# A change to a kernel

A Trainium2 kernel in raw Bass. Each change is traced through the code before it is run; then its result is given, and at the end why.

## The inputs

From the reference program:

~~~python
kernel_name = 'mk_conv_attn_hybrid_d4_conv_nhwc256_r2_5c16b1'
~~~

The reference program's inputs, by name, type and shape:

~~~text
x: float32 [1, 32, 32, 128]
L0_conv_qkv_w: float32 [384, 128]
L0_conv_qkv_b: float32 [384]
L0_conv_proj_w: float32 [128, 128]
L0_conv_proj_b: float32 [128]
L0_conv_rpb: float32 [8, 13, 13]
L1_conv_wq_proj: float32 [128, 128]
L1_conv_bq_proj: float32 [128]
L1_conv_wk_proj: float32 [128, 128]
L1_conv_bk_proj: float32 [128]
L1_conv_wv_proj: float32 [128, 128]
L1_conv_bv_proj: float32 [128]
L1_conv_wq_a: float32 [128, 128]
L1_conv_bq_a: float32 [128]
L1_conv_wk_a: float32 [128, 128]
L1_conv_bk_a: float32 [128]
L1_conv_wv_a: float32 [128, 128]
L1_conv_bv_a: float32 [128]
L1_conv_wo_a: float32 [128, 128]
L1_conv_bo_a: float32 [128]
L1_conv_conv_w: float32 [5, 5, 128, 128]
L1_conv_conv_b: float32 [128]
L1_conv_ln1_g: float32 [128]
L1_conv_ln1_b: float32 [128]
L1_conv_ln2_g: float32 [128]
L1_conv_ln2_b: float32 [128]
L2_attn_Wqkv: float32 [128, 384]
L2_attn_Wproj: float32 [128, 128]
L2_attn_bproj: float32 [128]
L2_ffn_Wr: float32 [128, 8]
L2_ffn_br: float32 [8]
L2_ffn_ln_g: float32 [8, 128]
L2_ffn_ln_b: float32 [8, 128]
L2_ffn_W1: float32 [8, 128, 512]
L2_ffn_b1: float32 [8, 512]
L2_ffn_W2: float32 [8, 512, 128]
L2_ffn_b2: float32 [8, 128]
L3_attn_W_q: float32 [128, 64]
L3_attn_W_k: float32 [128, 64]
L3_attn_W_v: float32 [128, 64]
L3_attn_W_o: float32 [64, 128]
L3_attn_b_o: float32 [128]
L3_ffn_gate_w: float32 [128, 8]
L3_ffn_gate_b: float32 [8]
L3_ffn_w1: float32 [8, 128, 512]
L3_ffn_b1: float32 [8, 512]
L3_ffn_w2: float32 [8, 512, 128]
L3_ffn_b2: float32 [8, 128]
~~~

## The kernel

This version passes the check below. Parts that the changes do not touch are left out, as marked.

~~~python
from contextlib import ExitStack
import concourse.bass as bass
from concourse import mybir
P = 128
IMG = 32
T = IMG * IMG // P
N = T * P
HALF = 512
F32 = mybir.dt.float32
F32R = mybir.dt.float32r
U32 = mybir.dt.uint32
U8 = mybir.dt.uint8
# ... lines 13 to 28 left out
K_COPIES, Q_COPIES = 4, 3
# ... lines 30 to 40 left out
E = 8
FH = 512
FC = FH // P
# ... lines 44 to 54 left out
for _name, _cols in (("n0_q_b", 4), ("n0_k_b", 4), ("n1_q_b", 4), ("n1_k_b", 4), ("L0_conv_proj_b", 1), ("L0_conv_qkv_b", 3),
                     ("L1_conv_bq_proj", 1), ("L1_conv_bk_proj", 1), ("L1_conv_bv_proj", 1),
                     ("L1_conv_conv_b", 1), ("L2_ffn_ln_g", E), ("L2_ffn_ln_b", E), ("L2_ffn_b1", E * FC),
                     ("L3_ffn_b1", E * FC), ("L3_ffn_b2", E)):
    VEC[_name] = (sum(c for _, c in VEC.values()), _cols)
NVEC = sum(c for _, c in VEC.values())
ROWVEC = ["L0_conv_v_b", "L1_conv_bv_a", "L1_conv_bo_a", "L1_conv_ln1_g", "L1_conv_ln1_b", "L1_conv_ln2_g",
          "L1_conv_ln2_b", "L2_attn_bproj", "L3_attn_b_o"]
NROW = len(ROWVEC) * P + 2 * E
# ... lines 64 to 75 stand in the diff
    "pool_made": [("kvpad_zero", 1), ("kv_high", 1), ("xb2_ready", 2),
                  ("xb3_ready", 2)],
    "stack_ps": [("n0_st_ps", 16), ("n1_st_ps", 16)],
    "stack_rounded": [("n0_xh", 16), ("n1_xh", 16)],
    "stacked": [("n0_st", 16), ("n1_st", 16)],
# ... lines 81 to 93 left out
    "turned_output": [("n0_oT", T), ("n1_oT", T), ("n2_oT", T), ("n3_oT", 4)],
    "projected_ps": [("n0_proj", T), ("n1_proj", T), ("n2_proj", T), ("n3_proj", T)],
    "residual_added": [("n0_add", T), ("n1_add", T), ("n2_add", T), ("n3_add", T)],
}
for _kind, _count in (("lg_ps", 2), ("lg", 1), ("ex", 1)):
# ... lines 99 to 105 stand in the diff
KINDS["attention_T"] = [("na_T", 2), ("nc_T", 2)]
PLACE = {name: (kind, sum(c for _, c in names[:i])) for kind, names in KINDS.items() for i, (name, _) in enumerate(names)}
class Chain:
    def __init__(self, eng, sem):
        self.eng, self.sem, self.n = eng, sem, 0
# ... lines 111 to 114 left out
def build(nc, A, out):
    with ExitStack() as ctx:
# ... lines 117 to 119 left out
        def sb(name, shape, dt=F32):
            return ctx.enter_context(nc.sbuf_tensor(name, shape, dt))
        sems = {}
        def S(name):
            name = PLACE.get(name, (name, 0))[0]
            if name not in sems:
                sems[name] = ctx.enter_context(nc.semaphore(name))
            return sems[name]
        def at(name, k):
            return S(name), PLACE.get(name, (name, 0))[1] + k
        ps = ctx.enter_context(nc.psum_tensor("ps", [P, 8, HALF], F32))
# ... lines 131 to 166 left out
        cT = sb("cT", [P, N])
# ... lines 168 to 179 left out
        bK = tabs[:, 2 * N:3 * N].rearrange("p (t c) -> p t c", t=T)
        cK = tabs[:, 3 * N:4 * N].rearrange("p (t c) -> p t c", t=T)
# ... lines 182 to 184 left out
        nT = sb("nT", [P, N])
# ... lines 186 to 188 left out
        bT = sb("bT", [P, N])
# ... lines 190 to 192 left out
        oT = sb("oT", [P, N])
        aK = sb("aK", [P, T, P])
# ... lines 195 to 217 left out
        pS = arena[:, 0:4 * HALF].rearrange("p (a k) -> p a k", a=4)
        pT = sb("pT", [P, 8, HALF])
# ... lines 220 to 223 left out
        mv = sb("mv", [P, 3, T, 2])
# ... lines 225 to 229 left out
        ve = sb("ve", [P, 3, T])
        rstd = sb("rstd", [P, 3, T])
# ... lines 232 to 235 left out
        lg = sb("lg", [P, T, E])
        lm = sb("lm", [P, T])
        ex = sb("ex", [P, T, E])
        rank = sb("rank", [P, T, E])
# ... lines 240 to 245 stand in the diff
        lmask = sb("lmask", [P, T], U8)
        nanm = sb("nanm", [P, T, P], U8)
# ... lines 248 to 253 stand in the diff
        places = cflat[:, 0:SLOTS]
        placecol = cflat[:, SLOTS:SLOTS + SC]
        placeoff = cflat[:, SLOTS + SC:SLOTS + SC + E]
        w3qk = cflat[:, 25 * P - 4 * U:25 * P].rearrange("p (a r u) -> p a r u", a=2, r=2)
# ... lines 258 to 261 left out
        slotrow = bT
# ... lines 263 to 266 left out
        def hid3(e):
            k = 2 * SLOTS + FC * CAP * (e % 2)
            return arena[:, k:k + FC * CAP].rearrange("p (c n) -> p c n", c=FC)
        def hot(t):
            return krf[:, SLOTS * (t % 2):SLOTS * (t % 2) + SLOTS]
        def hotT(i):
            i %= 6
            return qrf[:, HALF * i:HALF * i + HALF] if i < 4 else krf[:, 2 * SLOTS + HALF * (i - 4):2 * SLOTS + HALF * (i - 3)]
        out_v = out.rearrange("a (t r) w c -> (r w) (a t) c", t=T)
        def row(name):
            k = ROWVEC.index(name) * P
            return rows[:, k:k + P]
        def col(name, i=0):
            k = VEC[name][0] + i
            return vcols[:, k:k + 1]
        def halves(t):
            return t[:, 0:HALF], t[:, HALF:N]
# ... lines 284 to 302 left out
        def hid(e):
            return arena[:, 4096 * (e % 2):4096 * (e % 2) + 4096].rearrange("p (c n) -> p c n", c=FC)
# ... lines 305 to 311 left out
        def _(sp):
# ... lines 313 to 326 left out
            for e in range(E):
                sp.wait_ge(*at("m2_w_high", e + 1))
                sp.wait_ge(*at("m2_w_low", e + 1))
# ... lines 330 to 332 left out
            for i in range(2):
                sp.wait_ge(*at(f"y_ready_{i}", 1))
                sp.dma_start(out_v[:, 4 * i:4 * i + 4, :], aK[:, 4 * i:4 * i + 4, :]).then_inc(S("y_out"), 16)
            sp.wait_ge(*at("y_out", 2 * 16))
        @block.gpsimd
        def _(pool):
# ... lines 339 to 357 left out
            def root(name, i, src, dst, n):
                pool.wait_ge(*at(f"{name}_var", i + 1))
                pool.tensor_tensor(dst, src, nhalf[:, 0:n], ALU.pow).then_inc(S(f"{name}_root"), 1)
                pool.wait_ge(*at(f"{name}_root", i + 1))
            def token_root(name, i):
                k = NORMS.index(name) % 3
                root(name, i, ve[:, k, 4 * i:4 * i + 4], rstd[:, k, 4 * i:4 * i + 4], 4)
            def token_roots(name):
                token_root(name, 0)
                token_root(name, 1)
# ... lines 368 to 423 left out
            def split_stacks(name):
                for t in range(T):
# ... lines 426 to 433 left out
                    dst, mask = (qr[:, t % 2], mask2) if name == "n0" else (q1[t % Q_COPIES], mask2n)
                    pool.tensor_tensor(dst.rearrange("p (g a) n -> p g a n", a=2),
                                       qst[:, :, P * t:P * t + P].unsqueeze(2).broadcast_to([P, 4, 2, P]),
                                       mask[:, :].unsqueeze(1).unsqueeze(3).broadcast_to([P, 4, 2, P]),
                                       ALU.mult).then_inc(S(f"{name}_qm"), 1)
                    pool.wait_ge(*at(f"{name}_qm", t + 1))
                    if name == "n1":
# ... lines 441 to 445 left out
                        for j in range(KV):
                            r = pool.value_load(topi[t:t + 1, j:j + 1], min_val=0, max_val=T - 1)
                            pool.tensor_tensor(vfil[:, t % 2, j:j + 1, :], vaug[:, bass.ds(r, 1), :],
                                               ones[:, 0:1].unsqueeze(2).broadcast_to([P, 1, VW]),
                                               ALU.mult).then_inc(S("v_gathered"), 1)
# ... lines 451 to 456 left out
            def split_heads(name, src, mask, nh, scores, tiles=T):
                for t in range(tiles):
# ... lines 459 to 464 left out
                    pool.tensor_tensor(qm[:, t % 2, 0:nh, :],
                                       src[:, P * t:P * t + P].unsqueeze(1).broadcast_to([P, nh, P]),
                                       mask[:, :].unsqueeze(2).broadcast_to([P, nh, P]),
                                       ALU.mult).then_inc(S(f"{name}_qm"), 1)
                    pool.wait_ge(*at(f"{name}_qm", t + 1))
            small_consts()
            pool.tensor_scalar(bv_wide, ones[:, :], col("L1_conv_bv_proj"), 0.0, ALU.mult, ALU.add).then_inc(S("bv_wide"), 1)
            pool.wait_ge(*at("bv_wide", 1))
            pool.tensor_tensor(b_kv[:, :], col("L1_conv_bk_proj"), col("L1_conv_bv_proj"), ALU.add).then_inc(S("kv_fold"), 1)
# ... lines 474 to 481 left out
            pool.tensor_tensor(convw_low[:, :, :], convw[:, :, :], convw_high[:, :, :].bitcast(F32),
                               ALU.subtract).then_inc(S("conv_w_low"), 1)
# ... lines 484 to 491 left out
            for a in range(2):
                pool.tensor_scalar(lowbias[:, 1, a, :], b_fold[:, a, :], islow[:, 2 * a:2 * a + 1], 0.0,
                                   ALU.mult, ALU.add).then_inc(S("low_bias"), 1)
# ... lines 495 to 508 left out
            pool.tensor_tensor(kv_low, kvpad.rearrange("p r w -> p (r w)"), kv_high[:, :].bitcast(F32),
                               ALU.subtract).then_inc(S("kv_low"), 1)
            pool.wait_ge(*at("kv_low", 1))
            split_stacks("n1")
            token_root("ln2", 0)
# ... lines 514 to 516 left out
            token_root("na", 0)
            add_bias(0)
            for name in ("ln1", "ln2", "na"):
                token_root(name, 1)
            split_heads("n2", aT, mask4, NH4, "n2_s")
            def w_high(e):
                if e == 0:
                    pool.wait_ge(*at("fw_in", 32))
                if e >= 2:
                    pool.wait_ge(*at("m2_fc1", 8 * (e - 1)))
# ... lines 527 to 542 stand in the diff
                return pool.iota(dst, pattern, base=0, channel_multiplier=mult, allow_small_or_imprecise_dtypes=True)
            count(places, [[1, SLOTS]], 0).then_inc(S("places_ready"), 1)
            count(placecol, [[P, SC]], 1).then_inc(S("places_ready"), 1)
            count(placeoff, [[CAP, E]], 0).then_inc(S("places_ready"), 1)
            copy(onesr[:, :], ones[:, :]).then_inc(S("places_ready"), 1)
# ... lines 548 to 554 left out
            token_roots("nc")
            for t in range(0, T, 4):
                v = aK[:, t:t + 4, :]
                pool.wait_ge(*at("nc_norm", t + 4))
                link(pool.tensor_tensor(v, v, row("L3_attn_b_o").unsqueeze(1).broadcast_to([P, 4, P]), ALU.add))
                pool.tensor_tensor(v, v, bK[:, t:t + 4, :], ALU.add).then_inc(S("xb3_ready"), 1)
            for i in range(2):
                pool.wait_ge(*at("n3_k", i + 1))
                copy(halves(k_high)[i][0:U], halves(k_stack)[i][0:U].bitcast(F32)).then_inc(S("n3_k_high"), 1)
                pool.wait_ge(*at("n3_k_high", i + 1))
            token_roots("nd")
            pool.wait_ge(*at("nd_norm", T))
            pool.wait_ge(*at("x_high", 1))
            pool.tensor_tensor(xpart[:, 1, :, :], bK[:, :, :], xpart[:, 0, :, :].bitcast(F32), ALU.subtract).then_inc(S("x_low"), 1)
            pool.wait_ge(*at("m3_slot", 1))
            pool.tensor_tensor(slotd, ident[:, :].unsqueeze(1).broadcast_to([P, T, P]),
                               slot[:, :].unsqueeze(2).broadcast_to([P, T, P]), ALU.mult).then_inc(S("slot_diagonal"), 1)
            pool.wait_ge(*at("y_clean", 1))
            pool.tensor_tensor(aK[:, 0:4, :], aK[:, 0:4, :], cK[:, 0:4, :], ALU.add).then_inc(S("y_ready_0"), 1)
        @block.scalar
        def _(act):
            def evac2(dst, banks, ready, done, bias=None):
                for i in range(2):
                    act.wait_ge(*at(ready, i + 1))
                    if bias is None:
                        ins = act.activation(halves(dst)[i], ps[:, banks[i], :], ACT.Copy)
                    else:
                        ins = act.activation(halves(dst)[i], ps[:, banks[i], :], ACT.Identity, bias=bias)
                    ins.then_inc(S(done), 1)
            def turned_half(dst, bank, ready, done, i, rows=P):
                act.wait_ge(*at(ready, i + 1))
                act.activation(halves(dst)[i][0:rows], ps[0:rows, bank + i, :], ACT.Copy).then_inc(S(done), 1)
            def padded_image(i):
# ... lines 588 to 590 left out
                act.activation(kvpad[:, 2 + 16 * i:18 + 16 * i, 2:2 + IMG], ps[:, 6 + i, :].rearrange("p (r w) -> p r w", w=IMG),
                               ACT.Identity, bias=b_kv[:, :]).then_inc(S("kvpad_ready"), 1)
            def stack_highs(name, layer):
                for u in range(16):
# ... lines 595 to 598 left out
                    low = a + layer * a
                    act.activation(pT[:, u % 4, :].bitcast(F32R), ps[:, STACK_BANKS[name][u % 4], :], ACT.Identity,
                                   bias=lowbias[:, layer, a, k:k + 1], scale=islow[:, low:low + 1]).then_inc(S(f"{name}_xh"), 1)
# ... lines 602 to 607 left out
            def evac_pT(name, m, w):
# ... lines 609 to 611 left out
                act.activation(pT[:, m % 8, 0:w], ps[:, 4 + m % 2, 0:w], ACT.Copy).then_inc(S(f"{name}_pta"), 1)
            def o_copy(name, t, bank, rows=P):
                act.wait_ge(*at(f"{name}_ot", t + 1))
                act.activation(oT[0:rows, P * t:P * t + P], ps[0:rows, bank, 0:P], ACT.Copy).then_inc(S(f"{name}_oT"), 1)
            def output_steps(name, s):
                t, r = divmod(s - O_COPY, NH8)
                if r == 0 and 0 <= t < T:
                    act.wait_ge(*at(f"{name}_pv", 2 * t + 2))
                    act.activation(vsb[:, :, :], ps[:, 6 + t % 2, 0:2 * P].rearrange("p (a n) -> p a n", a=2),
                                   ACT.Copy).then_inc(S(f"{name}_vc"), 1)
# ... lines 622 to 625 left out
            for i in range(3):
# ... lines 627 to 629 left out
                act.activation(d, ps[:, i, 0:w].rearrange("p (t h d) -> p t h d", h=NH8, d=HD8), ACT.Copy).then_inc(S("n0_v"), 1)
            def folded(step):
                act.wait_ge(*at("fold_ps", step + 1))
                if step == 0:
                    act.activation(w_turned, ps[:, 3, 0:3 * P].rearrange("p (a c) -> p a c", a=3), ACT.Copy).then_inc(S("fold_turned"), 1)
                    act.activation(b_turned[:, :, :], ps[:, 3, 3 * P:3 * P + 8].rearrange("p (a k) -> p a k", a=2),
                                   ACT.Copy).then_inc(S("fold_turned"), 1)
                else:
                    act.activation(w_fold, ps[:, 3, :].rearrange("p (a c) -> p a c", a=4), ACT.Copy).then_inc(S("fold_made"), 1)
            for s in range(HEADS + N0_V + 17):
                n = s - N0_EXP
                if 0 <= n < HEADS:
# ... lines 642 to 644 left out
                    act.activation(v, v, ACT.Exp, bias=nmx[:, t, h:h + 1], scale=-1.0).then_inc(S("n0_p"), 1)
# ... lines 646 to 653 left out
            def conv_out(i):
                act.wait_ge(*at("conv_ps", i + 1))
                act.activation(halves(eT)[i], ps[:, 3, :], ACT.Identity, bias=col("L1_conv_conv_b")).then_inc(S("gT_ready"), 1)
            def maxima_rows(f):
                act.wait_ge(*at("n1_mr", f + 1))
                dst = q1[f // 2 % Q_COPIES][Q3:Q3 + 4, 4 * (f % 2):4 * (f % 2) + 4, :].rearrange("p (g a) n -> p g a n", a=2)
                for a in range(2):
                    act.activation(dst[:, :, a, :], ps[Q3:Q3 + 4, 2, 0:P].unsqueeze(1).broadcast_to([4, 2, P]), ACT.Copy,
                                   scale=parity[Q3:Q3 + 4, a:a + 1]).then_inc(S("n1_row"), 1)
            for s in range(HEADS + N1_V + 17):
# ... lines 664 to 672 left out
                if s in CONV_COPY:
                    conv_out(CONV_COPY.index(s))
                output_steps("n1", s - N1_V)
            for i in range(2):
                turned_half(nT, 0, "na_tps", "na_T", i)
                turned_half(bT, 4, "n2_k_ps", "n2_k", i)
            for s in range(T + 6):
                if s < T:
                    for h in range(NH4):
                        act.wait_ge(*at("n2_sr", NH4 * s + h + 1))
                        v = pS[:, s % 4, P * h:P * h + P]
                        act.activation(v, v, ACT.Exp, bias=nmx[:, s, h:h + 1], scale=-1.0).then_inc(S("n2_p"), 1)
# ... lines 685 to 688 left out
                if 0 <= t < T:
# ... lines 690 to 692 left out
                    act.activation(pT[:, t % 4, :], ps[:, 2 + t % 2, :], ACT.Copy).then_inc(S("n2_pta"), 1)
            def router_exp(pre):
                act.wait_ge(*at(f"{pre}_lg", 1))
                act.activation(ex[:, :, :], lg[:, :, :], ACT.Exp).then_inc(S(f"{pre}_ex"), 1)
            def expert_layer(pre, func):
# ... lines 698 to 706 stand in the diff
                act.preload_act_table(func)
                for e in range(E):
                    if 1 <= e < E - 1:
                        x_high(e + 1)
                    for c in range(2 * FC):
# ... lines 712 to 727 stand in the diff
            for i in range(2):
                act.wait_ge(*at("n3_q_ps", i + 1))
                act.activation(halves(q_high)[i], ps[:, 2 + i, :], ACT.Copy, scale=U ** -0.5).then_inc(S("n3_q_high"), 1)
                act.wait_ge(*at("n3_k_ps", i + 1))
                act.activation(halves(k_masked)[i], ps[:, 4 + i, :], ACT.Copy, scale=neglo[:, 0:1]).then_inc(S("n3_k_masked"), 1)
            def maxima_row(i):
                act.wait_ge(*at("n3_row_ps", i + 1))
                act.activation(halves(q_low)[i][U:U + 1], ps[0:1, 7, :], ACT.Copy).then_inc(S("n3_row"), 1)
            def turned_sums(u):
                act.wait_ge(*at("n3_pv", T * (u // 2 + 1)))
                act.activation(oT[0:U + 1, 2 * P * u:2 * P * u + 2 * P], ps[0:U + 1, 6 + u // 2, 2 * P * (u % 2):2 * P * (u % 2) + 2 * P],
                               ACT.Copy).then_inc(S("n3_oT"), 1)
# ... lines 740 to 752 left out
            evac2(nT, (0, 1), "nd_tps", "nd_T")
            act.activation(xpart[:, 0, :, :], bK[:, :, :], ACT.Copy).then_inc(S("x_high"), 1)
            router_exp("m3")
            act.wait_ge(*at("m3_gathered", T))
            for c in (0, 2):
                w = min(HALF, SLOTS - HALF * c)
                act.activation(xg[:, HALF * c:HALF * c + w], ps[:, c, 0:w], ACT.Copy).then_inc(S("m3_xg_act"), 1)
                if c == 0:
                    act.wait_ge(*at("slotrow_ps", 1))
                    act.activation(slotrow[:, :].rearrange("p (a n) -> p a n", a=2), ps[:, 6:8, :],
                                   ACT.Copy).then_inc(S("slotrow"), 1)
            def turned_high(g):
                act.wait_ge(*at("m3_turned_ps", g + 1))
                k0, k1 = TURNS[g]
                act.activation(ypart[:, 0, k0:k1, :], ps[:, 1 + g % 2, 0:P * (k1 - k0)].rearrange("p (k c) -> p k c", c=P),
                               ACT.Copy).then_inc(S("m3_high"), 1)
            for e in range(E):
                for c in range(FC):
# ... lines 771 to 773 left out
                    act.activation(hid3(e)[:, c, :], ps[:, 3 + 2 * (e % 2) + c // 2, CAP * (c % 2):CAP * (c % 2) + CAP],
                                   ACT.Relu, bias=col("L3_ffn_b1", FC * e + c)).then_inc(S("m3_h"), 1)
# ... lines 776 to 780 left out
            for i in range(2):
                act.wait_ge(*at("m3_combined", 15 + 5 * i))
                act.activation(halves(cT)[i], ps[:, 3 + i, :], ACT.Copy).then_inc(S("m3_outT"), 1)
        @block.tensor
        def _(pe):
            def mm(dst, lhsT, rhs, start=True, stop=True):
                return pe.matmul(dst, lhsT, rhs, start=start, stop=stop, skip_group_check=True)
            def warm(n, bank):
                for _ in range(n):
                    mm(ps[:, bank, 0:2 * P], w0[:, 0, :], first[:, 0:2 * P])
            def turn4(bank, srcs, cols=P, rows=P):
                for j, src in enumerate(srcs):
                    ins = pe.transpose(ps[0:rows, bank, cols * j:cols * j + cols], src, ident[0:cols, 0:cols])
                return ins
            def product(ready, banks, w, src, rows=P):
                for i in range(2):
                    mm(ps[0:rows, banks[i], :], w, halves(src)[i]).then_inc(S(ready), 1)
# ... lines 798 to 802 left out
            def tokens_to_channels(ready, banks, src, norm):
                for i in range(2):
                    pe.wait_ge(*at(norm, 4 * i + 4))
                    turn4(banks[i], [src[:, 4 * i + j, :] for j in range(4)]).then_inc(S(ready), 1)
            def group_average(i, bank):
# ... lines 808 to 810 left out
                mm(ps[:, bank, 0:2], gavg[:, :], ge[:, :]).then_inc(S("gn_avg"), 1)
# ... lines 812 to 828 left out
            mm(ps[:, 3, 8:9], w0[:, 3, :], col("L0_conv_qkv_b", 2)).then_inc(S("bias_through"), 1)
# ... lines 830 to 1043 left out
            def channels_half(norm, i):
                pe.wait_ge(*at(f"{norm}_norm", 4 * i + 4))
                turn4(i, [bK[:, 4 * i + j, :] for j in range(4)]).then_inc(S(f"{norm}_tps"), 1)
# ... lines 1047 to 1054 left out
            for i in range(2):
                channels_half("na", i)
                pe.wait_ge(*at("na_T", i + 1))
                mm(ps[:, 2 + i, :], w2a[:, 0:P], halves(nT)[i]).then_inc(S("n2_q_ps"), 1)
                mm(ps[:, 4 + i, :], w2a[:, P:2 * P], halves(nT)[i]).then_inc(S("n2_k_ps"), 1)
# ... lines 1060 to 1063 left out
            for s in range(T + 6):
                if s < T:
# ... lines 1066 to 1068 left out
                    for h in range(NH4):
                        mm(ps[:, s % 2, P * h:P * h + P], qm[:, s % 2, h, :],
                           bT[:, P * s:P * s + P]).then_inc(S("n2_s"), 1)
# ... lines 1072 to 1078 left out
                if 0 <= t < T:
# ... lines 1080 to 1082 left out
                    turn4(2 + t % 2, [pS[:, t % 4, P * h:P * h + P] for h in range(NH4)]).then_inc(S("n2_pt"), 1)
# ... lines 1084 to 1092 left out
                if 0 <= t < T:
# ... lines 1094 to 1096 left out
                    mm(ps[:, 7, 0:P], oT[:, P * t:P * t + P], w2p[:, :]).then_inc(S("n2_proj"), 1)
            def router(pre, k, bank, src, ready, tiles):
                for t in tiles:
                    if t % 4 == 0:
                        pe.wait_ge(*at(ready, t // 4 + 1))
                    ins = mm(ps[:, bank, E * t:E * t + E], src[:, P * t:P * t + P], rout[:, k, :])
                    if t % 4 == 3:
                        ins.then_inc(S(f"{pre}_lg_ps"), 1)
            def experts(pre, x_ready, w_ready):
                def fc2(e):
                    w_ready(e, 1)
                    for t in range(T):
                        bank = 4 + 2 * (e % 2) + t // 4
                        if t % 4 == 0:
                            if e < 2:
                                pe.wait_ge(*at(f"{pre}_b2", 2))
                            else:
                                pe.wait_ge(*at(f"{pre}_acc", T * (e - 2) + t + 4))
                            pe.wait_ge(*at(f"{pre}_h", 2 * FC * (e + 1)))
                        for c in range(FC):
                            ins = mm(ps[:, bank, P * (t % 4):P * (t % 4) + P], hid(e)[:, c, P * t:P * t + P],
                                     fw2[:, e, c, :], start=c == 0, stop=c == FC - 1)
                        if t % 4 == 3:
                            ins.then_inc(S(f"{pre}_fc2"), 1)
                def second_biases():
                    pe.wait_ge(*at("fb2_in", 16))
                    for i in range(2):
                        pe.wait_ge(*at(f"{pre}_cwT", i + 1))
# ... lines 1125 to 1127 left out
                        ins.then_inc(S(f"{pre}_b2_ps"), 1)
                for e in range(E):
                    x_ready(e)
                    w_ready(e, 0)
                    for c in range(2 * FC):
                        g = 2 * FC * e + c
                        if g == 2 * FC + 4:
# ... lines 1135 to 1143 stand in the diff
                        for i in range(2):
                            for j in range(4):
                                ins = pe.transpose(ps[0:E, 4 + i, P * j:P * j + P], cw[:, 4 * i + j, :], ident[:, :])
                            ins.then_inc(S(f"{pre}_cwt_ps"), 1)
# ... lines 1148 to 1164 stand in the diff
            warm(7, 3)
            pe.wait_ge(*at("m2_acc", T * E))
            channels_half("nc", 0)
            warm(4, 3)
            channels_half("nc", 1)
            pe.wait_ge(*at("w3_twice", 1))
            for i in range(2):
                pe.wait_ge(*at("nc_T", i + 1))
                for a, name in enumerate(("n3_q_ps", "n3_k_ps")):
                    mm(ps[:, 2 + 2 * a + i, :], w3qk[:, a, :, :].rearrange("p r u -> p (r u)"), halves(nT)[i]).then_inc(S(name), 1)
            for i in range(2):
                values_half("n3", i, w3q[:, 2, :], U)
            def n3_scores(t):
                if t >= 2:
                    pe.wait_ge(*at("n3_nmx", t - 1))
                for i in range(2):
                    mm(ps[:, 2 * (t % 2) + i, :], q_high[:, P * t:P * t + P], halves(k_stack)[i], stop=False)
                    ins = mm(ps[:, 2 * (t % 2) + i, :], q_low[0:U, P * t:P * t + P], halves(k_stack)[i][0:U], start=False)
# ... lines 1183 to 1190 left out
            def n3_turned_scores(g):
# ... lines 1192 to 1196 left out
                mm(ps[:, 4 + g % 2, :], k_stack[:, P * j:P * j + P], halves(q_high)[i], stop=False)
                mm(ps[:, 4 + g % 2, :], k_high[0:U + 1, P * j:P * j + P], halves(q_low)[i][0:U + 1],
# ... lines 1199 to 1203 left out
            def n3_project(t):
# ... lines 1205 to 1209 left out
                mm(ps[:, t % 4, 0:P + 1], oT[0:U + 1, P * t:P * t + P], w3o[:, :]).then_inc(S("n3_proj"), 1)
# ... lines 1211 to 1245 left out
            pe.wait_ge(*at("x_low", 1))
# ... lines 1247 to 1259 left out
            def m3_fc2(e):
                pe.wait_ge(*at("m3_h", FC * (e + 1)))
# ... lines 1262 to 1266 left out
            def m3_turn(g):
# ... lines 1268 to 1271 left out
                turn4(1 + g % 2, [yT[:, P * k:P * k + P] for k in range(k0, k1)]).then_inc(S("m3_turned_ps"), 1)
            def m3_out_turn(i):
                pe.wait_ge(*at("m3_outT", i + 1))
                turn4(5 + i, [halves(cT)[i][:, P * j:P * j + P] for j in range(4)]).then_inc(S("m3_out_ps"), 1)
# ... lines 1276 to 1289 left out
            for e in range(E):
# ... lines 1291 to 1298 left out
                if e >= 2:
                    pe.wait_ge(*at("m3_h", FC * (e - 1)))
# ... lines 1301 to 1317 left out
        def _(dve):
            link = Chain(dve, S("dve_chain"))
            def group_norm(i, bank, norm):
                if i == 0:
                    for k in range(2):
                        link(dve.bn_stats(st[:, 0, k, :], halves(xT)[k]))
                    link(dve.bn_aggr(mv[:, 0, 0, :], st[:, 0, 0:2, :]))
                else:
                    dve.wait_ge(*at("g1_st", T))
                    link(dve.bn_aggr(mv[:, 0, 0, :], st[:, 0, :, :]))
                link(dve.tensor_copy(ge[:, 0:1], mv[:, 0, 0, 0:1]))
                dve.scalar_tensor_tensor(ge[:, 1:2], mv[:, 0, 0, 0:1], mv[:, 0, 0, 0:1], mv[:, 0, 0, 1:2],
                                         ALU.mult, ALU.add).then_inc(S("gn_stats"), 1)
                dve.wait_ge(*at("gn_avg", i + 1))
                dve.tensor_copy(gm[:, :], ps[:, bank, 0:2]).then_inc(S("gn_read"), 1)
                dve.wait_ge(*at("gn_read", i + 1))
                link(dve.scalar_tensor_tensor(gv[:, :], gm[:, 0:1], gm[:, 0:1], gm[:, 1:2], ALU.mult, ALU.subtract))
                dve.tensor_scalar(gv[:, :], gv[:, :], -1.0, 1e-5, ALU.mult, ALU.add).then_inc(S("g_var"), 1)
                dve.wait_ge(*at("g_root", i + 1))
                for k in range(2):
                    dve.tensor_scalar(halves(nT)[k], halves(xT)[k], gm[:, 0:1], grs[:, :],
                                      ALU.subtract, ALU.mult).then_inc(S(norm), 1)
            def stats_of(name, src, t):
                dve.bn_stats(st[:, NORMS.index(name) % 3, t, :], src[:, t, :]).then_inc(S(f"{name}_norm_st"), 1)
            def mean_of(name, t):
                k = NORMS.index(name) % 3
                dve.wait_ge(*at(f"{name}_norm_st", t + 1))
# ... lines 1345 to 1350 stand in the diff
                k = NORMS.index(name) % 3
# ... lines 1352 to 1357 stand in the diff
                    stats_of(name, src, t)
                for t in range(4 * i, 4 * i + 4):
                    mean_of(name, t)
            def normalise_half(name, src, dst, i):
                for t in range(4 * i, 4 * i + 4):
                    normalise_tile(name, src, dst, t)
# ... lines 1364 to 1366 left out
            def bias_tables(part):
# ... lines 1368 to 1370 left out
                for k, (tab, l0, l1) in enumerate(((tab_i, 0, LR), (tab_t, LR - KW, LR), (tab_b, 0, KW))):
# ... lines 1372 to 1377 left out
            dve.tensor_tensor(proj_b[:, :], ps[:, 3, 8:9], col("L0_conv_proj_b"), ALU.add).then_inc(S("proj_bias"), 1)
# ... lines 1379 to 1385 left out
            def stack_lows(name):
                for v in range(16):
                    if name == "n1" and v == 5:
                        dve.wait_ge(*at("loc_ps", 1))
                        for a, bias in enumerate(("L1_conv_bq_proj", "L1_conv_bk_proj")):
                            dve.tensor_scalar(loc[:, a, :], ps[:, 5, T * a:T * a + T], 1.0 / P, col(bias),
                                              ALU.mult, ALU.add).then_inc(S("loc_ready"), 1)
# ... lines 1393 to 1395 left out
                    dst = qst if v % 2 else kr if name == "n0" else kst
                    dve.wait_ge(*at(f"{name}_xh", v + 1))
                    bias = b_fold[:, 1 - v % 2, g:g + 1] if name == "n1" else col("n0_q_b" if v % 2 else "n0_k_b", g)
                    dve.scalar_tensor_tensor(dst[:, g, HALF * i:HALF * i + HALF], ps[:, STACK_BANKS[name][v % 4], :], bias, pT[:, v % 4, :],
                                             ALU.add, ALU.subtract).then_inc(S(f"{name}_st"), 1)
# ... lines 1401 to 1420 left out
            def normalise(name, t, bank, nh, hd, step=None):
# ... lines 1422 to 1426 left out
                dve.tensor_tensor(oK[:, t % 2, 0:nh * hd].rearrange("p (h d) -> p h d", h=nh), o[:, :, 0:hd],
                                  rs[:, t % 2, 0:nh].unsqueeze(2).broadcast_to([P, nh, hd]),
                                  ALU.mult).then_inc(S(f"{name}_o"), 1)
# ... lines 1430 to 1459 left out
            dve.tensor_reduce(n_mean[:, :], nT[:, :].rearrange("p (t n) -> p t n", t=T), AX.X, ALU.add).then_inc(S("loc_sum"), 1)
            dve.wait_ge(*at("bias_fold", 1))
            stack_lows("n1")
            def residual(ready, done, banks, dst, bias, halves_of=(0, 1)):
                for i in halves_of:
                    dve.wait_ge(*at(ready, i + 1))
                    dve.tensor_tensor(dst[:, 4 * i:4 * i + 4, :], ps[:, banks[i], :].rearrange("p (t c) -> p t c", t=4),
                                      row(bias).unsqueeze(1).broadcast_to([P, 4, P]), ALU.add).then_inc(S(done), 1)
# ... lines 1468 to 1473 left out
            def gain_tile(name, src, gain, t):
                dve.wait_ge(*at(f"{name}_norm_mv", t + 1))
                dve.scalar_tensor_tensor(src[:, t, :], src[:, t, :], mv[:, NORMS.index(name) % 3, t, 0:1], row(gain),
                                         ALU.subtract, ALU.mult).then_inc(S(f"{name}_norm_gain"), 1)
            def add_tile(name, src, plus, t):
                dve.wait_ge(*at(f"{name}_root", t // 4 + 1))
                dve.wait_ge(*at(f"{name}_norm_gain", t + 1))
                dve.scalar_tensor_tensor(plus[:, t, :], src[:, t, :], rstd[:, NORMS.index(name) % 3, t:t + 1], plus[:, t, :],
                                         ALU.mult, ALU.add).then_inc(S(f"{name}_norm"), 1)
# ... lines 1483 to 1512 left out
            for s in range(HEADS + N1_V + 17):
# ... lines 1514 to 1517 left out
                if r == 0 and 0 <= t < T:
                    dve.wait_ge(*at("n1_proj", t + 1))
                    dve.tensor_tensor(bK[:, t, :], ps[:, 6 + t % 2, 0:P], bK[:, t, :], ALU.add).then_inc(S("n1_add"), 1)
# ... lines 1521 to 1541 left out
            def n2_queries(i):
                dve.wait_ge(*at("n2_q_ps", i + 1))
                dve.tensor_scalar(halves(aT)[i], ps[:, 2 + i, :], HD4 ** -0.5, None, ALU.mult).then_inc(S("n2_q"), 1)
# ... lines 1545 to 1552 left out
            for t in range(4, T):
                gain_tile("ln2", cK, "L1_conv_ln2_g", t)
            n2_queries(0)
            for t in range(4, T):
                add_tile("ln2", cK, aK, t)
            half_stats("na", aK, 1, "ln2")
            dve.wait_ge(*at("ones_cols", 3))
            n2_values(0)
            normalise_half("na", aK, bK, 1)
            n2_queries(1)
            n2_values(1)
            for s in range(T + 7):
# ... lines 1565 to 1572 left out
                if 0 <= t < T:
                    dve.wait_ge(*at("n2_add", t + 1))
                    stats_of("nb", aK, t)
# ... lines 1576 to 1580 left out
                if 0 <= t < T:
                    dve.wait_ge(*at("n2_proj", t + 1))
                    dve.wait_ge(*at("xb2_ready", t // 4 + 1))
                    dve.tensor_tensor(aK[:, t, :], ps[:, 7, 0:P], aK[:, t, :], ALU.add).then_inc(S("n2_add"), 1)
                t = s - 6
                if 0 <= t < T:
# ... lines 1587 to 1601 stand in the diff
                dve.wait_ge(*at(f"{pre}_lg", 1))
            tril = tril8[:, :, :].unsqueeze(1).broadcast_to([P, T, E, E])
            def rank_experts():
                li = lg[:, :, :].unsqueeze(3).broadcast_to([P, T, E, E])
                lj = lg[:, :, :].unsqueeze(2).broadcast_to([P, T, E, E])
                link(dve.tensor_tensor(cm2, lj, li, ALU.is_equal))
                link(dve.tensor_tensor(cm2, cm2, tril, ALU.mult))
                link(dve.tensor_tensor(cmp_, lj, li, ALU.is_gt))
                link(dve.tensor_tensor(cmp_, cmp_, cm2, ALU.add))
                link(dve.tensor_reduce(rank[:, :, :], cmp_, AX.X, ALU.add))
# ... lines 1612 to 1621 stand in the diff
                                  ALU.subtract).then_inc(S("m2_w_low"), 1)
            def accumulate(pre, acc):
                for e in range(E):
                    if e + 2 < E:
                        x_low(e + 2)
                        w_low(e + 2)
                    for t in range(T):
                        if t % 4 == 0:
                            dve.wait_ge(*at(f"{pre}_fc2", 2 * e + t // 4 + 1))
                        if e:
                            dve.wait_ge(*at(f"{pre}_acc", T * (e - 1) + t + 1))
                        dve.scalar_tensor_tensor(acc[:, t, :], ps[:, 4 + 2 * (e % 2) + t // 4, P * (t % 4):P * (t % 4) + P],
                                                 cw[:, t, e:e + 1], acc[:, t, :],
                                                 ALU.mult, ALU.add).then_inc(S(f"{pre}_acc"), 1)
                        if e == E - 1 and t % 4 == 3:
                            dve.wait_ge(*at(f"{pre}_acc", T * e + t + 1))
                            for u in range(t - 3, t + 1):
# ... lines 1639 to 1653 stand in the diff
            link(dve.tensor_reduce(sm[:, :], ex[:, :, :], AX.X, ALU.add))
            link(dve.reciprocal(rsm[:, :], sm[:, :]))
            dve.tensor_tensor(cw[:, :, :], ex[:, :, :], over_experts(rsm[:, :]), ALU.mult).then_inc(S("m2_cw"), 1)
            for i in range(2):
                dve.wait_ge(*at("m2_b2_ps", i + 1))
                v = aK[:, 4 * i:4 * i + 4, :]
                dve.tensor_tensor(v, ps[:, 6 + i, :].rearrange("p (t c) -> p t c", t=4), v, ALU.add).then_inc(S("m2_b2"), 1)
            dve.wait_ge(*at("m2_b2", 2))
            accumulate("m2", aK)
            dve.wait_ge(*at("m2_acc", T * E))
            normalise_half("nc", aK, bK, 0)
            normalise_half("nc", aK, bK, 1)
            for i in range(2):
                dve.wait_ge(*at("n3_q_high", i + 1))
                dve.scalar_tensor_tensor(halves(q_low)[i][0:U], ps[0:U, 2 + i, :], U ** -0.5,
                                         halves(q_high)[i][0:U].bitcast(F32), ALU.mult, ALU.subtract).then_inc(S("n3_q"), 1)
                dve.wait_ge(*at("n3_k_masked", i + 1))
                dve.tensor_tensor(halves(k_stack)[i], ps[:, 4 + i, :], halves(k_masked)[i].bitcast(F32),
# ... lines 1672 to 1679 left out
            for t in range(T):
                dve.wait_ge(*at("n3_proj", t + 1))
                link(dve.reciprocal(rs[:, t % 2, 0:1], ps[:, t % 4, P:P + 1]))
                dve.scalar_tensor_tensor(aK[:, t, :], ps[:, t % 4, 0:P], rs[:, t % 2, 0:1], aK[:, t, :],
                                         ALU.mult, ALU.add).then_inc(S("n3_add"), 1)
                dve.wait_ge(*at("n3_add", t + 1))
                stats_of("nd", aK, t)
# ... lines 1687 to 1694 left out
            dve.scalar_tensor_tensor(rank[:, :, :], cw[:, :, :], 1.0, kept[:, :, :], ALU.is_lt, ALU.mult).then_inc(S("m3_hot"), 1)
# ... lines 1696 to 1721 left out
            dve.tensor_copy(xg[:, HALF:2 * HALF], ps[:, 1, :]).then_inc(S("m3_xg_dve"), 1)
# ... lines 1723 to 1729 left out
            def turned_low(g):
                dve.wait_ge(*at("m3_high", g + 1))
                k0, k1 = TURNS[g]
                dve.tensor_tensor(ypart[:, 1, k0:k1, :], ps[:, 1 + g % 2, 0:P * (k1 - k0)].rearrange("p (k c) -> p k c", c=P),
                                  ypart[:, 0, k0:k1, :].bitcast(F32), ALU.subtract).then_inc(S("m3_low"), 1)
            made = 0
            for e in range(E):
# ... lines 1737 to 1740 left out
                dve.tensor_scalar(yT[:, CAP * e:CAP * e + CAP], ps[:, 0 if e % 2 else 7, 0:CAP], col("L3_ffn_b2", e), 0.5,
                                  ALU.add, ALU.mult).then_inc(S("m3_y"), 1)
# ... lines 1743 to 1811 left out
~~~

## The check

Each version is built for the chip and then run in the instruction-level simulator with its race detector on. The run must end, and the outputs must be finite and agree with the reference within bounds. A version can fail by a data race, a semaphore race, a deadlock, NaN or inf, wrong values, a read of memory that it has not written, or a refusal by the build. The simulator fills memory that was never written with NaN and refuses most reads of bytes that still belong to an earlier tile.

## Change 1, to the kernel above

~~~diff
--- before.py
+++ after.py
@@ -64,12 +64,11 @@
 PASSES = ((0, 0), (0, 1), (1, 0))
 NORMS = ["ln1", "ln2", "na", "nb", "nn", "nc", "nd"]
 KINDS = {
-    "turned_ps": [("x1t_ps", 2), ("n1t_ps", 2), ("gt_ps", 2), ("nb_tps", 2),
-                  ("nn_tps", 2), ("nd_tps", 2)],
+    "turned_ps": [("x1t_ps", 2), ("n1t_ps", 2), ("gt_ps", 2), ("nn_tps", 2), ("nd_tps", 2)],
     "product_ps": [("kv_ps", 2), ("conv_ps", 2)],
     "values_ps": [("n0_v_ps", 3), ("l1_v_ps", 2)],
     "act_copied": [("n0_v", 3), ("fold_turned", 2), ("fold_made", 1), ("kvpad_ready", 2), ("gT_ready", 2),
-                   ("nb_T", 2), ("m2_xT", 2), ("nd_T", 2)],
+                   ("m2_xT", 2), ("nd_T", 2)],
     "dve_made": [("loc_sum", 1), ("loc_ready", 2),
                  ("topi_ready", 1), ("l1_v", 2), ("x1_tok", 2), ("n1_tok", 2), ("g_tok", 2)],
     "normalised": [("g0_norm", 2), ("g1_norm", 2)],
@@ -99,7 +98,7 @@
     KINDS["expert_" + _kind] = [(f"m2_{_kind}", _count), (f"m3_{_kind}", _count)]
 for _group in (("ln1", "nb", "nc", "nd"), ("ln2", "nn")):
     for _suffix, _count in (("norm", T), ("norm_st", T), ("norm_mv", T), ("var", 2), ("root", 2)):
-        KINDS[f"{_group[0]}_{_suffix}_and_later"] = [(f"{x}_{_suffix}", _count) for x in _group]
+        KINDS[f"{_group[0]}_{_suffix}_and_later"] = [(f"{x}_{_suffix}", _count) for x in _group if (x, _suffix) != ("nb", "norm")]
 for _suffix in ("q_ps", "k_ps", "v_ps", "q", "k", "v"):
     KINDS["attention_" + _suffix] = [(f"{x}_{_suffix}", 2) for x in ("n2", "n3")]
 KINDS["attention_tps"] = [("na_tps", 2), ("nc_tps", 2)]
@@ -240,6 +239,7 @@
         cw = sb("cw", [P, T, E])
         sm = sb("sm", [P, T])
         rsm = sb("rsm", [P, T])
+        once = sb("once", [P, T])
         kept = sb("kept", [P, T, E])
         before = sb("before", [P, T, E])
         before2 = sb("before2", [P, T, E])
@@ -248,6 +248,12 @@
         fills = sb("fills", [P, 1, P])
         q_high, k_stack, q_low, k_high = (kr[:, i, :] for i in range(4))
         k_masked = qr[:, :, :, :].rearrange("p b h n -> p (b h n)")
+        def x_cuts(e, *tiles):
+            return list(zip(*map(halves, tiles))) if e == 0 else [tuple(v[:, :] for v in tiles)]
+        def x_pieces(e):
+            return e + 2
+        def cell(e, c):
+            return (c % FC, c // FC) if e == 0 else (c // 2, c % 2)
         xpart2 = kr[:, :, :].rearrange("p (b a) n -> p b a n", b=2)
         wpart2 = qr[:, :, :, :].rearrange("p b (a c) n -> p b a (c n)", a=2)
         cflat = convw[:, :, :].rearrange("p k c -> p (k c)")
@@ -527,16 +533,18 @@
                 copy(wpart2[:, e % 2, 0, :], fw1[:, e, :]).then_inc(S("m2_w_high"), 1)
             w_high(0)
             w_high(1)
-            token_roots("nb")
-            token_roots("nn")
+            for i in range(2):
+                token_root("nn", i)
+                token_root("nb", i)
             for e in range(E):
                 dst = (bT, cT)[e % 2]
-                if e == 0:
-                    pool.wait_ge(*at("m2_xT", 2))
                 if e >= 2:
-                    pool.wait_ge(*at("m2_x_low", e - 1))
-                pool.tensor_scalar(dst[:, :], nT[:, :], col("L2_ffn_ln_g", e), col("L2_ffn_ln_b", e),
-                                   ALU.mult, ALU.add).then_inc(S("m2_xe"), 1)
+                    pool.wait_ge(*at("m2_x_low", x_pieces(e - 2)))
+                for i, (v, x) in enumerate(x_cuts(e, dst, nT)):
+                    if e == 0:
+                        pool.wait_ge(*at("m2_xT", i + 1))
+                    pool.tensor_scalar(v, x, col("L2_ffn_ln_g", e), col("L2_ffn_ln_b", e),
+                                       ALU.mult, ALU.add).then_inc(S("m2_xe"), 1)
                 if 1 <= e < E - 1:
                     w_high(e + 1)
             def count(dst, pattern, mult):
@@ -698,9 +706,13 @@
                 def x_high(e):
                     if e >= 2:
                         act.wait_ge(*at("m2_fc1", 8 * (e - 1)))
-                    act.activation(xpart2[:, e % 2, 0, :], nT[:, :], ACT.Identity, bias=col("L2_ffn_ln_b", e),
-                                   scale=col("L2_ffn_ln_g", e)).then_inc(S("m2_x_high"), 1)
-                act.wait_ge(*at("m2_xT", 2))
+                    for i, (v, x) in enumerate(x_cuts(e, xpart2[:, e % 2, 0, :], nT)):
+                        if e == 0:
+                            act.wait_ge(*at("nn_tps", i + 1))
+                            act.activation(x, ps[:, 2 + i, :], ACT.Copy).then_inc(S("m2_xT"), 1)
+                            act.wait_ge(*at("m2_xT", i + 1))
+                        act.activation(v, x, ACT.Identity, bias=col("L2_ffn_ln_b", e),
+                                       scale=col("L2_ffn_ln_g", e)).then_inc(S("m2_x_high"), 1)
                 x_high(0)
                 x_high(1)
                 router_exp(pre)
@@ -712,16 +724,15 @@
                         act.wait_ge(*at(f"{pre}_fc1", 2 * FC * e + c + 1))
                         if e >= 2 and c == 0:
                             act.wait_ge(*at(f"{pre}_fc2", 2 * (e - 1)))
-                        act.activation(hid(e)[:, c // 2, HALF * (c % 2):HALF * (c % 2) + HALF], ps[:, c % 4, :], func,
-                                       bias=col("L2_ffn_b1", FC * e + c // 2)
+                        k, i = cell(e, c)
+                        act.activation(hid(e)[:, k, HALF * i:HALF * i + HALF], ps[:, c % 4, :], func,
+                                       bias=col("L2_ffn_b1", FC * e + k)
                                        ).then_inc(S(f"{pre}_h"), 1)
                     if e == 0:
                         for i in range(2):
                             act.wait_ge(*at(f"{pre}_cwt_ps", i + 1))
                             act.activation(cwT[:, HALF * i:HALF * i + HALF], ps[0:E, 4 + i, :],
                                            ACT.Copy).then_inc(S(f"{pre}_cwT"), 1)
-            evac2(oT, (0, 1), "nb_tps", "nb_T")
-            evac2(nT, (2, 3), "nn_tps", "m2_xT")
             expert_layer("m2", ACT.Gelu)
             for i in range(2):
                 turned_half(nT, 0, "nc_tps", "nc_T", i)
@@ -1135,9 +1146,13 @@
                             second_biases()
                         if g >= 4:
                             pe.wait_ge(*at(f"{pre}_h", g - 3))
+                        n, i = cell(e, c)
+                        if e == 0 and c == FC:
+                            pe.wait_ge(*at("m2_x_high", 2))
+                            pe.wait_ge(*at("m2_x_low", 2))
                         for k, (a, b) in enumerate(PASSES):
-                            ins = mm(ps[:, c % 4, :], wpart2[:, e % 2, a, P * (c // 2):P * (c // 2) + P],
-                                     halves(xpart2[:, e % 2, b, :])[c % 2], start=k == 0, stop=k == 2)
+                            ins = mm(ps[:, c % 4, :], wpart2[:, e % 2, a, P * n:P * n + P],
+                                     halves(xpart2[:, e % 2, b, :])[i], start=k == 0, stop=k == 2)
                         ins.then_inc(S(f"{pre}_fc1"), 1)
                     if e == 0:
                         pe.wait_ge(*at(f"{pre}_cw", 1))
@@ -1148,17 +1163,18 @@
                     if e:
                         fc2(e - 1)
                 fc2(E - 1)
+            for i in range(2):
+                warm((2, 4)[i], 5)
+                pe.wait_ge(*at("nn_norm", 4 * i + 4))
+                turn4(2 + i, [cK[:, 4 * i + j, :] for j in range(4)]).then_inc(S("nn_tps"), 1)
+                router("m2", 0, 4, nT, "m2_xT", range(4 * i, 4 * i + 4))
             warm(2, 5)
-            tokens_to_channels("nb_tps", (0, 1), bK, "nb_norm")
-            router("m2", 0, 4, oT, "nb_T", range(0, 4))
-            tokens_to_channels("nn_tps", (2, 3), cK, "nn_norm")
-            router("m2", 0, 4, oT, "nb_T", range(4, T))
-            warm(2, 5)
-            pe.wait_ge(*at("m2_xT", 2))
             def m2_w(e, second):
                 pe.wait_ge(*at("fw_in", 32))
             def m2_parts(e):
-                for name in ("m2_x_high", "m2_x_low", "m2_w_high", "m2_w_low"):
+                for name in ("m2_x_high", "m2_x_low"):
+                    pe.wait_ge(*at(name, x_pieces(e) if e else 1))
+                for name in ("m2_w_high", "m2_w_low"):
                     pe.wait_ge(*at(name, e + 1))
             experts("m2", m2_parts, m2_w)
             pe.wait_ge(*at("w3_in", 16))
@@ -1345,6 +1361,9 @@
                 dve.bn_aggr(mv[:, k, t, :], st[:, k, t, :]).then_inc(S(f"{name}_norm_mv"), 1)
                 if t % 4 == 3:
                     dve.wait_ge(*at(f"{name}_norm_mv", t + 1))
+                    if name == "nb":
+                        dve.tensor_scalar(ve[:, NORMS.index("nn") % 3, t - 3:t + 1], mv[:, k, t - 3:t + 1, 1], 1.0 + 1e-5, 1e-10,
+                                          ALU.mult, ALU.add).then_inc(S("nn_var"), 1)
                     dve.tensor_scalar(ve[:, k, t - 3:t + 1], mv[:, k, t - 3:t + 1, 1], 1e-5, None,
                                       ALU.add).then_inc(S(f"{name}_var"), 1)
             def normalise_tile(name, src, dst, t):
@@ -1352,6 +1371,10 @@
                 dve.wait_ge(*at(f"{name}_root", t // 4 + 1))
                 dve.tensor_scalar(dst[:, t, :], src[:, t, :], mv[:, k, t, 0:1], rstd[:, k, t:t + 1],
                                   ALU.subtract, ALU.mult).then_inc(S(f"{name}_norm"), 1)
+            def normalise_twice(t):
+                dve.wait_ge(*at("nn_root", t // 4 + 1))
+                dve.tensor_scalar(cK[:, t, :], aK[:, t, :], mv[:, NORMS.index("nb") % 3, t, 0:1],
+                                  rstd[:, NORMS.index("nn") % 3, t:t + 1], ALU.subtract, ALU.mult).then_inc(S("nn_norm"), 1)
             def half_stats(name, src, i, before):
                 dve.wait_ge(*at(f"{before}_norm", 4 * i + 4))
                 for t in range(4 * i, 4 * i + 4):
@@ -1587,15 +1610,17 @@
                     mean_of("nb", t)
                 if s in (T + 4, T + 5):
                     for t in (2 * (s - T - 4), 2 * (s - T - 4) + 1):
-                        normalise_tile("nb", aK, bK, t)
-                if s == T + 6:
-                    half_stats("nn", bK, 0, "nb")
+                        normalise_twice(t)
             dve.wait_ge(*at("n2_add", T))
             def over_experts(v):
                 return v.unsqueeze(2).broadcast_to([P, T, E])
-            def router_logits(pre, k, bank):
+            def router_logits(pre, k, bank, factor=None):
                 dve.wait_ge(*at(f"{pre}_lg_ps", 2))
-                link(dve.tensor_tensor(lg[:, :, :], ps[:, bank, 0:T * E].rearrange("p (t e) -> p t e", e=E),
+                logits = ps[:, bank, 0:T * E].rearrange("p (t e) -> p t e", e=E)
+                if factor is not None:
+                    link(dve.tensor_tensor(lg[:, :, :], logits, over_experts(factor[:, :]), ALU.mult))
+                    logits = lg[:, :, :]
+                link(dve.tensor_tensor(lg[:, :, :], logits,
                                        rrow[:, k, :].unsqueeze(1).broadcast_to([P, T, E]), ALU.add))
                 link(dve.tensor_reduce(lm[:, :], lg[:, :, :], AX.X, ALU.max))
                 dve.tensor_tensor(lg[:, :, :], lg[:, :, :], over_experts(lm[:, :]), ALU.subtract).then_inc(S(f"{pre}_lg"), 1)
@@ -1612,10 +1637,11 @@
             def x_low(e):
                 if e >= 2:
                     dve.wait_ge(*at("m2_fc1", 8 * (e - 1)))
-                dve.wait_ge(*at("m2_xe", e + 1))
-                dve.wait_ge(*at("m2_x_high", e + 1))
-                dve.tensor_tensor(xpart2[:, e % 2, 1, :], (bT, cT)[e % 2][:, :], xpart2[:, e % 2, 0, :].bitcast(F32),
-                                  ALU.subtract).then_inc(S("m2_x_low"), 1)
+                for i, (low, x, high) in enumerate(x_cuts(e, xpart2[:, e % 2, 1, :], (bT, cT)[e % 2], xpart2[:, e % 2, 0, :])):
+                    n = x_pieces(e) if e else i + 1
+                    dve.wait_ge(*at("m2_xe", n))
+                    dve.wait_ge(*at("m2_x_high", n))
+                    dve.tensor_tensor(low, x, high.bitcast(F32), ALU.subtract).then_inc(S("m2_x_low"), 1)
             def w_low(e):
                 dve.wait_ge(*at("m2_w_high", e + 1))
                 dve.tensor_tensor(wpart2[:, e % 2, 1, :], fw1[:, e, :], wpart2[:, e % 2, 0, :].bitcast(F32),
@@ -1639,15 +1665,16 @@
                                 stats_of("nc", acc, u)
                             for u in range(t - 3, t + 1):
                                 mean_of("nc", u)
-            normalise_half("nb", aK, bK, 1)
-            half_stats("nn", bK, 1, "nb")
-            for i in range(2):
-                normalise_half("nn", bK, cK, i)
+            for t in range(4, T):
+                normalise_twice(t)
             w_low(0)
+            x_low(0)
             w_low(1)
-            x_low(0)
-            router_logits("m2", 0, 4)
             x_low(1)
+            dve.wait_ge(*at("nb_root", 2))
+            link(dve.tensor_tensor(once[:, :], ve[:, NORMS.index("nn") % 3, :], rstd[:, NORMS.index("nn") % 3, :], ALU.mult))
+            link(dve.tensor_tensor(once[:, :], once[:, :], rstd[:, NORMS.index("nb") % 3, :], ALU.mult))
+            router_logits("m2", 0, 4, once)
             rank_experts()
             dve.wait_ge(*at("m2_ex", 1))
             link(dve.scalar_tensor_tensor(ex[:, :, :], rank[:, :, :], 2.0, ex[:, :, :], ALU.is_lt, ALU.mult))
~~~

### Trace

1. Hunks in order.
- KINDS: `nb_tps` and `nb_T` leave `turned_ps` and `act_copied`; `nb_norm` leaves the `ln1` norm group.
- `once`, [P, 8] fp32, 32 bytes per partition, is new.
- `x_cuts`, `x_pieces`, `cell` are new.
- Pool: root order becomes nn0, nb0, nn1, nb1; `m2_xe` for e=0 comes in halves.
- Act: evacuation of banks 2, 3 moves into `x_high(0)`, the oT evacuation goes, and `cell` picks the hidden cell.
- PE: fc1 order for e=0; one transpose chain from cK; router reads nT into bank 4; `m2_parts` has new counts.
- DVE: `nn_var` computed in `mean_of("nb")`; `normalise_twice`; a factor in `router_logits`; `x_low` in pieces; `x_low(1)` before the logits.

2. Renumbering. `turned_ps` has x1t, n1t, gt before nn, so `nn_tps` 1, 2 are values 7, 8. In `act_copied` the counts 3+2+1+2+2 give 10, so `m2_xT` is 11, 12 and `nd_T` 13, 14. The ln1 norm group gives `nc_norm` values 9..16. All printed nb_norm increments and waits (`normalise_tile("nb"...)`, `half_stats("nn", bK, ...)`, the PE's nb transposes) are deleted together. `nn_norm_st` and `nn_norm_mv` have no increments now, but they stand last in their groups and no printed line waits on them. The numbering agrees.

3. Is the algebra right? With variance v, nb gives (x-m)(v+e)^-1/2. Its variance is v/(v+e), so nn multiplies by (v/(v+e)+e)^-1/2. The product is (v+e(v+e))^-1/2 = (v(1+e)+e²)^-1/2. The line has `1.0 + 1e-5, 1e-10` with mult, add, which matches. The router wants nb = nn · r_nb/r_nn. Since ve_nn·r_nn = 1/r_nn, `once` = ve_nn · r_nn · r_nb is that factor, applied before `rrow` is added. Both steps are linear per token, so the logits agree up to rounding.

4. Slots. NORMS indices mod 3: ln2 and nn are 1, nb is 0. `mean_of("nb", 3)` waits `nb_norm_mv` 4, then writes ve[:, 1, 0:4] (`nn_var` 1) and ve[:, 0, 0:4] (`nb_var` 1). Does that overwrite ve or rstd of ln2 while in use? DVE's ln2 `add_tile` waited `ln2_root` 8//4 = 2, after Pool's reads of ve. `half_stats("na", aK, 1, "ln2")` waited `ln2_norm` 8, so the reads of rstd[:, 1] ended before `nn_var` could be raised. Pool's write of rstd follows `nn_var`. No overlap remains.

5. DVE loop. `mean_of("nb", t)` runs with t = s-6: t=3 at s=9, t=7 at s=13. At s=12 `normalise_twice(0)` waits `nn_root` 1. Pool has it after `nn_var` 1 from s=9; its next waits, `nb_var` 1 and `nn_var` 2, need only DVE. At s=13 tiles 2, 3 follow; s=14 does nothing of this; after the loop tiles 4..7 wait `nn_root` 2, raised from s=13's variance. In `normalise_twice`, aK was covered by the `n2_add` waits and mv by `nb_norm_mv` 4 and 8. cK was last read by ln2's `add_tile`, completed per step 4. The cycle question is answered: Pool raises `nn_root` 1 before it waits for `nn_var` 2, and `nn_root` 2 before it waits for `m2_xT`.

6. `once` reads ve[:, 1] and rstd[:, 1], covered by the `nn_root` 2 wait, and rstd[:, 0], covered by `dve.wait_ge(*at("nb_root", 2))`. Each product goes through `link`, whose body is left out; the kernel uses it for exactly such chains. In `router_logits` only one input is in PSUM, and the second op reads lg in SBUF. The Trainium skill's PSUM page allows a Vector instruction one PSUM tensor input; both obey. SBUF growth is 32 bytes and the total cannot be formed.

7. PE prologue. i=0: `warm(2, 5)` at the same place as before, wait `nn_norm` 4, transpose into bank 2, then router waits `m2_xT` 1. Act supplies that after `nn_tps` 1. i=1: `warm(4, 5)`, wait `nn_norm` 8, bank 3, router waits `m2_xT` 2. Were banks 2, 3, 4 still being read by others? `nn_norm` 4 comes at s=13, and PE itself had issued all eight `n2_proj` matmuls, which need oT copies and hence the upstream evacuations; some n2 waits are left out. Act reads bank 2 while PE stands at the router's wait for `m2_xT` 1; its writes to 4, 5 and 3 come only after that. `lg_ps` is raised at t=3 and t=7, and DVE waits 2. Every router matmul has start and stop set in its own columns, so clearing bits costs nothing.

8. Act `x_high(0)`: i=0 copies bank 2 to nT half 0, `m2_xT` 1, waits for it itself, then writes xpart2[:, 0, 0, half 0], `m2_x_high` 1. i=1 likewise gives 2. `x_high(1)` takes one full piece, giving 3; e=7 gives 9 = `x_pieces(7)`. The reads of nT by `x_high(1)` follow its own wait of `m2_xT` 2. The old nT readers, the na matmuls, precede `nn_tps` on PE, whose matmuls complete in order.

9. Pool: e=0 waits `m2_xT` 1, 2, writing bT halves (`m2_xe` 1, 2); e=1 writes cT, 3. bT's readers, n2 score matmuls, precede `nn_tps`. e=2 waits `m2_x_low` at x_pieces(0) = 2, the count after both halves of bT were consumed; e=7 waits x_pieces(5) = 7, right for low pieces of e=5. DVE `x_low(0)` waits 1 then 2 on both semaphores, `x_low(1)` waits 3, `x_low(4)` waits 6. Correct.

10. Does `x_low(1)` ahead of the logits deadlock? It needs `m2_x_high` 3, issued by Act before `router_exp`, and `m2_xe` 3 from Pool, with no DVE wait at e=1. `w_low(0)`, `w_low(1)` need Pool's w_high, issued before the roots. Then logits, `m2_lg`, exp. No cycle.

11. fc1, e=0: `m2_parts` waits high and low 1. c=0..3 give (n, i) = (0..3, 0), banks 0..3, reading only half 0. At c=4 the waits of 2 come, then (0..3, 1). Act computes the same `cell`, so bank c%4 lands in hid(0)[:, k, half i] with bias k. All eight cells are written once; fc2 waits `m2_h` 8. For e=1, c=5: (2, 1), as before; the wait is 3. Is bank 3's copy finished before c=3? The router's wait of `m2_xT` 2 came earlier on PE. Bank 4 is read by DVE for logits, while cwT transposes there wait `m2_cw`.

12. Python and shapes: `halves` on 2-D slices gives pairs, `zip` pairs them, and high is bitcast only at use. `over_experts` is defined before `router_logits`; m3's default factor None keeps its path. bK is no longer written by nb; its next printed writer is nc's normalise, and no printed reader of the nb value remains.

13. Weighing: nothing printed fails. The riskiest new access is fc1's start on half 0 of xpart2 for e=0, closed by the waits of 1 in `m2_parts`; half 1 is closed by `pe.wait_ge(*at("m2_x_high", 2))` and its `m2_x_low` twin at c == FC. What remains is an unseen wait with an old count, or a rounding change in the routing near a tie. The forecast is a pass.

Verdict before the run: it passes the check (chance of passing: 88 in 100).

### Result

The version passed the check. It also gave the right result on a Trainium2 chip.

## Why change 1 passed

A near version failed with a data race:

~~~text
RaceCondition: Single-core race (core 0)
READ(nT) without proper synchronization with prior op WRITE(nT) which is Activation instruction #320, but this READ is only synchronized with Activation instructions through #319.
Prior Instruction I-1778 : ACT Activation wait:S[turned_ps]>=8 out=[dt.float32@nT_set+512:[[1024, 128], [1, 512]]] in=[dt.float32@ps_set+1536:[[4096, 128], [1, 512]], 0, 1, 0] func=ActivationFunctionType.Copy  update:S[act_copied]++1
[cut]
~~~

From that version to this one:

~~~diff
--- before.py
+++ after.py
@@ -707,5 +707,9 @@
                     if e >= 2:
                         act.wait_ge(*at("m2_fc1", 8 * (e - 1)))
-                    for v, x in x_cuts(e, xpart2[:, e % 2, 0, :], nT):
+                    for i, (v, x) in enumerate(x_cuts(e, xpart2[:, e % 2, 0, :], nT)):
+                        if e == 0:
+                            act.wait_ge(*at("nn_tps", i + 1))
+                            act.activation(x, ps[:, 2 + i, :], ACT.Copy).then_inc(S("m2_xT"), 1)
+                            act.wait_ge(*at("m2_xT", i + 1))
                         act.activation(v, x, ACT.Identity, bias=col("L2_ffn_ln_b", e),
                                        scale=col("L2_ffn_ln_g", e)).then_inc(S("m2_x_high"), 1)
@@ -730,5 +734,4 @@
                             act.activation(cwT[:, HALF * i:HALF * i + HALF], ps[0:E, 4 + i, :],
                                            ACT.Copy).then_inc(S(f"{pre}_cwT"), 1)
-            evac2(nT, (2, 3), "nn_tps", "m2_xT")
             expert_layer("m2", ACT.Gelu)
             for i in range(2):
~~~

The easiest place to break is in `x_high(0)`, where the Scalar engine reads nT right after writing it. For each half it copies bank 2 + i into nT, raises `m2_xT`, runs `act.wait_ge(*at("m2_xT", i + 1))`, and only then reads that half with the Identity activation. `x_high(1)` reads all of nT after the second of those waits.

The near version ran `evac2(nT, (2, 3), "nn_tps", "m2_xT")` first, and its `x_high` held no wait on `m2_xT`. The message names the write: a Copy into `nT_set+512`, the second half, from `ps_set+1536`, bank 3, after `turned_ps` >= 8, which is `nn_tps` 2. The read was ordered only through #319, likely the first half's copy. The cut text does not name the reader; a Scalar Identity of `x_high` is likely, since Pool and the router wait on `m2_xT` themselves.

The deciding rule is in the message: the read must be synchronized with the write's completion. The Trainium skill's Vector engine page supports it for the chip: a ScalarE accumulator output used as the next op's `scale`, with no semaphore between, was read stale. In the old kernel `act.wait_ge(*at("m2_xT", 2))` stood before `x_high(0)`.

The trace in hindsight. The forecast was right. Step 8 decided it: it notes that Act raises `m2_xT` 1, "waits for it itself", and then writes the high part, and that `x_high(1)` follows the wait on 2. Step 13 ranked fc1's start on half 0 as riskier, while the near run failed on nT.

Step 6 rested on the left-out body of `link`, and step 7 partly on left-out n2 waits. The pass settles these doubts for the simulator, along with the rounding doubt of step 13 for the inputs run; the chip run separately gave the right result.

To carry over. When a change splits or moves a copy that the same Scalar queue reads next, check that each reading piece comes after a wait that covers the completion of the copy of that piece, or after an explicit drain; queue order alone does not replace it.
